# A change to a kernel

A Trainium2 kernel in raw Bass. Each change is traced through the code before it is run; then its result is given, and at the end why.

## The inputs

From the reference program:

~~~python
kernel_name = 'mk_metaformer_d4_conv_nchw128_r2_08458f'
~~~

The reference program's inputs, by name, type and shape:

~~~text
x: float32 [4, 64, 128, 128]
L0_conv_qkv_w: float32 [192, 64]
L0_conv_proj_w: float32 [64, 64]
L0_conv_proj_b: float32 [64]
L0_conv_bias_table: float32 [225, 4]
L0_ffn_gate_w: float32 [32, 64]
L0_ffn_gate_b: float32 [32]
L0_ffn_weight1: float32 [32, 65, 256]
L0_ffn_weight2: float32 [32, 257, 64]
L1_conv_gamma: float32 [64]
L1_conv_beta: float32 [64]
L1_conv_w_lbp: float32 [64, 64, 3, 3]
L1_conv_w_1x1: float32 [64, 64, 1, 1]
L1_conv_b_1x1: float32 [64]
L1_ffn_router_w: float32 [64, 8]
L1_ffn_router_b: float32 [8]
L1_ffn_expert_w: float32 [8, 64, 64]
L1_ffn_expert_b: float32 [8, 64]
L2_conv_kernel_td: float32 [64, 1, 9, 64]
L2_conv_kernel_dt: float32 [64, 1, 9, 64]
L2_conv_kernel_lr: float32 [64, 1, 9, 64]
L2_conv_kernel_rl: float32 [64, 1, 9, 64]
L2_ffn_gate_w: float32 [32, 64]
L2_ffn_gate_b: float32 [32]
L2_ffn_weight1: float32 [32, 65, 256]
L2_ffn_weight2: float32 [32, 257, 64]
L3_conv_w_d: float32 [4, 64, 1, 1, 1]
L3_conv_w_u: float32 [4, 64, 1, 3, 3]
L3_conv_w_r: float32 [4, 64, 1, 3, 3]
L3_conv_w_l: float32 [4, 64, 1, 3, 3]
L3_conv_bn_d: float32 [4, 4, 64]
L3_conv_bn_u: float32 [4, 4, 64]
L3_conv_bn_r: float32 [4, 4, 64]
L3_conv_bn_l: float32 [4, 4, 64]
L3_ffn_router_w: float32 [64, 8]
L3_ffn_router_b: float32 [8]
L3_ffn_expert_w: float32 [8, 64, 64]
L3_ffn_expert_b: float32 [8, 64]
~~~

## The kernel

This version passes the check below. Parts that the changes do not touch are left out, as marked.

~~~python
import numpy as np
import concourse.bass as bass
from concourse import mybir
from contextlib import ExitStack
FP32 = mybir.dt.float32
ALU = mybir.AluOpType
ACT = mybir.ActivationFunctionType
AX = mybir.AxisListType
B, C, H, W = 4, 64, 128, 128
S = H * W
class Link:
    def __init__(self, eng, sem):
        self.eng, self.sem, self.base, self.n = eng, sem, 0, 0
# ... lines 14 to 17 left out
    def mark(self, ins):
        ins.then_inc(self.sem, 1)
        self.n += 1
        return self.n
    def until(self, n):
        self.eng.wait_ge(self.sem, self.base + n)
    def enter(self, i, per_iteration):
        self.start, self.per = self.base + self.n, per_iteration
        self.base, self.n = self.start + i * per_iteration, 0
    def leave(self, iterations):
        assert self.n == self.per, (self.n, self.per)
        self.base, self.n = self.start + iterations * self.per, 0
class Arena:
# ... lines 31 to 36 left out
    def sb(self, name, shape, dt=FP32):
        return self.ctx.enter_context(self.nc.sbuf_tensor(f"{self.stage}_{name}", shape, dt))
    def ps(self, name, shape, dt=FP32):
        return self.ctx.enter_context(self.nc.psum_tensor(f"{self.stage}_{name}", shape, dt))
    def sem(self, name):
        self.sems.append(self.nc.alloc_semaphore(name=f"{self.stage}_{name}"))
        return self.sems[-1]
def eye(pool, link, m):
    link(pool.memset(m, 0.0))
    link(pool.affine_select(out=m, in_=m, compare_op=ALU.not_equal, fill=1.0, base=0,
                            pattern=[[-1, 128]], channel_multiplier=1))
# ... lines 48 to 69 left out
def stage_window_attention(nc, x, qkv_w, proj_w, proj_b, bias_table, tok):
    WS, NH, SHIFT = 8, 4, 4
    STEP = 4
    NSTEP = W // WS // STEP
    T = STEP * WS * WS
    STRIPS = H // WS
    NX = 4
# ... lines 77 to 96 left out
        bias = a.sb("bias", [128, 2, 2, NH, 64])
        cut = a.sb("cut", [128, 3, 64])
        xs = a.sb("xs", [128, NX, 8, 128])
# ... lines 100 to 102 left out
        qs = a.sb("qs", [128, STEP, 2, 64])
        ks = a.sb("ks", [128, NH, T])
        vs = a.sb("vs", [128, NSTEP, STEP, 128])
# ... lines 106 to 126 left out
        x_in = [a.sem(f"x_in{i}") for i in range(NX)]
# ... lines 128 to 156 left out
        stored = [a.sem(f"stored{i}") for i in range(2)]
# ... lines 158 to 564 left out
def stage_choice_ffn(nc, stage, tok, gate_w, gate_b, weight1, weight2):
    E, K, HID = 32, 8, 256
    TS = 8
    TILE = 128 * TS
    NT = S // TILE
    EPS = 1e-5
    POOL_SCALES = (1, 3)
    with ExitStack() as ctx:
# ... lines 573 to 585 left out
        xs = a.sb("xs", [128, B, TS, C])
# ... lines 587 to 592 left out
        at = a.sb("at", [128, K], U32)
# ... lines 594 to 600 left out
        rows = a.sb("rows", [128, K, C])
# ... lines 602 to 611 left out
        same = a.sb("same", [128, 2, K, 128])
# ... lines 613 to 620 left out
        pC = a.ps("pC", [128, 512])
# ... lines 622 to 631 left out
        x_in = [a.sem(f"x_in{i}") for i in range(B)]
# ... lines 633 to 669 left out
        def _(sp):
# ... lines 671 to 686 left out
        def _(pool):
# ... lines 688 to 723 left out
        def _(dve):
# ... lines 725 to 740 left out
            def scale(t, b, n):
# ... lines 742 to 794 left out
        def _(act):
# ... lines 796 to 809 left out
            def save_logits(t, b, n):
# ... lines 811 to 814 left out
                for m in range(2):
                    act.activation(out[:, m, :, :], pG[m][:, :].rearrange("q (j p) -> q j p", p=128), ACT.Identity,
                                   bias=gb[:, 0:1]).then_inc(logits_saved, 1)
# ... lines 818 to 836 left out
        def _(pe):
# ... lines 838 to 887 left out
            for j in range(K):
# ... lines 889 to 892 left out
                for k in range(j, K):
                    m = same_before[:, j % 2, :] if k == j else same[:, j % 2, k, :]
                    ins = pe.matmul(pB[:, k:k + 1], m, ones[:, 0:1], start=(j == 0 and k == 0), stop=(k == j),
                                    skip_group_check=True)
                ins.then_inc(summed, 1)
def stage_conv_bn(nc, tok, gamma, beta, w_lbp, w_1x1, b_1x1):
    TS = 8
    TILE = 128 * TS
    R, P2 = TILE // W, W // 2
    NT = S // TILE
    EPS_LN, EPS_BN = 1e-6, 1e-5
    POOL_SCALES = (1, 3)
    with ExitStack() as ctx:
# ... lines 906 to 910 left out
        bias = a.sb("bias", [128, 1, 2, C])
# ... lines 912 to 920 left out
        xs = a.sb("xs", [128, B, TS, C])
# ... lines 922 to 931 left out
        pC = [a.ps(f"pC{i}", [128, 512]) for i in range(2)]
# ... lines 933 to 941 left out
        x_in = [a.sem(f"x_in{i}") for i in range(B)]
# ... lines 943 to 960 left out
        conv_ready = a.sem("conv_ready")
        y_ready = a.sem("y_ready")
        mixed = a.sem("mixed")
        sum_ready = a.sem("sum_ready")
        stored = [a.sem(f"stored{i}") for i in range(2)]
# ... lines 966 to 968 left out
        def over_strips(eng, body, link=None, per=0):
# ... lines 970 to 986 left out
        def _(sp):
# ... lines 988 to 990 left out
            for p in range(2):
                part = slice(64 * p, 64 * p + 64)
# ... lines 993 to 1021 left out
        def _(pool):
# ... lines 1023 to 1037 left out
            for k in (0, 64, -64):
                link(pool.affine_select(out=halves[:, :], in_=halves[:, :], compare_op=ALU.not_equal, fill=0.5,
                                        base=k, pattern=[[-1, 128]], channel_multiplier=1))
# ... lines 1041 to 1062 left out
        def _(dve):
# ... lines 1064 to 1075 left out
            for m, pi, po, tap in parity_blocks(3, 1):
                rows, cols = slice(64 * pi, 64 * pi + 64), slice(64 * po, 64 * po + 64)
# ... lines 1078 to 1088 left out
            def scale(t, b, n):
# ... lines 1090 to 1114 left out
            def add_relu(b, i, n, par):
                dve.wait_ge(conv_ready, n + 3)
                dve.wait_ge(mixed, n + 1)
                dve.scalar_tensor_tensor(y[:, par, :, :].rearrange("p r w -> p (r w)"), pC[par][:, :], 0.0,
                                         u_flat(b, i), ALU.max, ALU.add).then_inc(y_ready, 1)
            def u_flat(b, i):
                return u[:, :, :, :].rearrange("p b r w -> p (b r w)")[:, bass.ds((b * H + i * R) * P2, R * P2)]
            def add_rest(n, par):
                dve.wait_ge(mixed, n + 3)
                dve.wait_ge(r_biased, n + 1)
                dve.wait_ge(stored[par], 8 * (n - par) + 16)
                dve.tensor_tensor(h[:, par, :, :].rearrange("p t c -> p (t c)"),
                                  xs[:, par, :, :].rearrange("p t c -> p (t c)"), pY[par][:, :], ALU.add).then_inc(sum_ready, 1)
# ... lines 1128 to 1132 left out
        def _(act):
# ... lines 1134 to 1138 left out
            def root(t, b, n):
                s = st[:, b, 1, :]
                act.wait_ge(var_ready, n + 3)
                act.activation(s, s, ACT.Sqrt, bias=eps[:, 0:1], scale=1.0 / C).then_inc(std_ready, 1)
            def save(t, b, n):
                act.wait_ge(h_turned, n + 5)
                dst = u[:, b, bass.ds(t * R, R), :].rearrange("q r (a j) -> q j r a", j=TS // 2)
# ... lines 1146 to 1149 left out
            act.activation(mv[:, 4:5], pC[1][:, 0:1], ACT.Sqrt, bias=eps[:, 1:2]).then_inc(bn_std, 1)
            act.wait_ge(bn_ready, 1)
            def normalise(b, i, n, par, top, bottom):
                act.wait_ge(conv_ready, n + 1)
                r0, r1 = int(top), R + 2 - int(bottom)
                kw = dict(bias=mv[:, 5:6], scale=mv[:, 4:5])
# ... lines 1156 to 1159 left out
                src = u[:, b, bass.ds(i * R + r0 - 1, r1 - r0), :]
                act.activation(xn[:, par, r0:r1, :], src, ACT.Identity, **kw)
                for p in range(2):
                    rows = slice(64 * p, 64 * p + 64)
# ... lines 1164 to 1170 left out
        def _(pe):
# ... lines 1172 to 1177 left out
            pe.transpose(pC[0][:, 0:128], w1_rows[:, :], ident[:, :]).then_inc(w_turned, 1)
# ... lines 1179 to 1181 left out
            pe.sem_inc(y_ready, 1)
            pe.sem_inc(mixed, 2)
            pe.sem_inc(conv_ready, 1)
# ... lines 1185 to 1192 left out
            for k in range(2):
                pe.wait_ge(mean_in, k + 1)
                pe.matmul(pC[k][:, 0:1], halves[:, :], mv[:, k:k + 1], start=True, stop=True).then_inc(mean_out, 1)
            def convolve(n, par):
                pe.wait_ge(xn_ready, n + 1)
                pe.wait_ge(y_ready, n + 1)
                for k in range(3):
                    for beside, src in enumerate((xn, xb)):
                        ins = pe.matmul(pC[par][:, :], wc[:, k, beside, :], src[:, par, k:k + R, :],
                                        start=(k == 0 and not beside), stop=(k == 2 and beside == 1))
                ins.then_inc(conv_ready, 1)
            def mix(n, par):
                pe.wait_ge(y_ready, n + 3)
# ... lines 1206 to 1212 left out
            with pe.Fori(0, B * NT // 2 - 1) as t:
# ... lines 1214 to 1226 left out
def since(eng, sem, value):
    if not isinstance(value, int) or value > 0:
        eng.wait_ge(sem, value)
def stage_top2_ffn(nc, stage, tok, router_w, router_b, expert_w, expert_b, gate_rows, rows=None, image=None):
    E = 8
    TS = 8
    J = 2 * TS
    TILE = 128 * TS
    NB = B * S // (2 * TILE)
    EPS = 1e-5
    BIG = 1e30
    XR = 6
    HR = 3
    with ExitStack() as ctx:
# ... lines 1241 to 1247 left out
        xs = a.sb("xs", [128, XR, 2, TS, C] if rows is None else [128, TS, C])
# ... lines 1249 to 1257 left out
        one = a.sb("one", [128, 2, J, E])
# ... lines 1259 to 1267 left out
        y = a.sb("y", [128, 2, 2, TS, C]) if rows is None else None
# ... lines 1269 to 1278 left out
        x_in = [a.sem(f"x_in{i}") for i in range(XR if rows is None else 1)]
# ... lines 1280 to 1302 left out
        y_ready = a.sem("y_ready")
        stored = [a.sem(f"stored{i}") for i in range(2)]
        block = ctx.enter_context(nc.Block())
        def over_beats(eng, body, link=None, per=0):
# ... lines 1307 to 1309 left out
            with eng.Fori(0, loops) as t:
# ... lines 1311 to 1316 left out
            for n in range(2 + 6 * loops, NB):
                body(Beat(n, n % 6, n // 6))
        def tokens(m):
# ... lines 1320 to 1326 stand in the diff
            return rows.rearrange("p c b w -> p (b w) c")[:, bass.ds(m.n * J + TS * i, TS), :]
        def y_of(m, i):
            v = y[:, m.k % 2, i, :, :] if rows is None else x_of(m, i)
            return v.rearrange("p (s q) c -> p q s c", s=2)
        @block.sync
        def _(sp):
# ... lines 1333 to 1335 left out
            sp.dma_start(rl, router_w[C - 1:C, :].rearrange("a e -> (a e)").partition_broadcast(128)).then_inc(w_in, 16)
            for q in range(4):
                two = expert_w[2 * q:2 * q + 2, :, :]
                sp.dma_start(ew[:, q, :], two.rearrange("a d c -> d a c")).then_inc(w_in, 16)
                sp.dma_start(el[:, q, :],
                             two[:, C - 1, :].partition_broadcast(C)).then_inc(w_in, 16)
            def load(m):
                since(sp, out_ready, 2 * (m - XR) + 2)
                sp.dma_start(xs[:, m % XR, :, :, :].rearrange("p a j c -> p a (j c)"),
# ... lines 1345 to 1351 stand in the diff
                             gs[:, m % 2, :]).then_inc(g_out[m % 2], 16)
            def spread_gates(m, i):
                sp.wait_ge(g_out[m % 2], 16 * (m // 2 + 1))
                for q in range(4):
                    since(sp, mixed, 8 * (m - 1) + 4 * i + q + 1)
                    src = gate_rows[m, 2 * q:2 * q + 2, 1024 * i:1024 * i + 1024]
                    sp.dma_start(z[:, i, q, :], src.partition_broadcast(C)).then_inc(g_in[i][q], 16)
            def store(m):
                if rows is None:
                    sp.wait_ge(y_ready, 2 * m + 2)
                    sp.dma_start(tokens(m), y[:, m % 2, :, :, :].rearrange("p a j c -> p a (j c)")).then_inc(stored[m % 2], 16)
                elif (m + 1) * J % W == 0:
# ... lines 1364 to 1371 stand in the diff
            sp.wait_ge(w_cut, 1)
            sp.dma_start(rw[126:127, 0:E], router_b.rearrange("(a e) -> a e", a=1)).then_inc(b_in, 16)
            sp.dma_start(ew[126:128, :, :], expert_b.rearrange("(q a) c -> a q c", a=2)).then_inc(b_in, 16)
            if rows is not None:
# ... lines 1376 to 1380 left out
            for n in range(NB):
                if rows is None and XR <= n + 4 < NB:
                    load(n + 4)
                if rows is not None and 2 * n + 7 < 2 * NB:
# ... lines 1385 to 1390 left out
                if rows is not None and 2 * n + 8 < 2 * NB:
# ... lines 1392 to 1394 left out
            store(NB - 1)
            if rows is None:
# ... lines 1397 to 1403 stand in the diff
            pool.memset(eps[:, :], EPS)
            pool.memset(rw[:, :], 0.0)
            pool.memset(h[:, :, :, :, :], 1.0)
            eye(pool, link, ident[:, :])
            pool.iota(order_i[:, :], pattern=[[-1, E]], base=E, channel_multiplier=0).then_inc(const_ready, 1)
            if rows is not None:
                def join(m):
                    for i in range(2):
                        pool.wait_ge(x_in[0], 32 * m.n + 16 * i + 16)
                        pool.tensor_tensor(x_of(m, i), x_of(m, i), xs[:, :, :], ALU.add).then_inc(joined, 1)
                over_beats(pool, join)
        @block.vector
        def _(dve):
# ... lines 1417 to 1424 left out
            def stats(m):
                if rows is None:
                    dve.wait_ge(x_in[m.k], m.q * 16 + 16)
# ... lines 1428 to 1498 left out
        def _(act):
            act.wait_ge(const_ready, 1)
            def root(m):
                act.wait_ge(var_ready, m.n + 1)
                act.activation(mom[:, 2, :], mom[:, 2, :], ACT.Sqrt, bias=eps[:, 0:1], scale=1.0 / C).then_inc(std_ready, 1)
            def normalise(m, i):
# ... lines 1505 to 1507 left out
                for j in range(TS):
                    at = slice(TS * i + j, TS * i + j + 1)
                    ins = act.activation(h[:, i, j, 0:C - 1, :], bcast(x[:, j, 0:C - 1], C - 1, 2), ACT.Identity,
                                         bias=nm[:, m.k % 2, at], scale=sd[:, m.k % 2, at])
# ... lines 1512 to 1532 left out
            def finish(m, i):
# ... lines 1534 to 1537 left out
                act.activation(y_of(m, i), pY[i][:, :].rearrange("p (q s c) -> p q s c", q=4, s=2),
                               ACT.Copy).then_inc(y_ready, 1)
# ... lines 1540 to 1579 left out
        def _(pe):
# ... lines 1581 to 1655 left out
def stage_sweeps(nc, tok, kernels):
    TS = 8
    TILE = 128 * TS
    R, P2 = TILE // W, W // 2
    NT = S // TILE
    KW = 9
    PAD = 2
    EPS = 1e-6
    STEPS = H - 1
    BL = 8
    NB = W // BL
    POOL_SCALES = (1, 3)
    with ExitStack() as ctx:
# ... lines 1669 to 1675 left out
        xs = a.sb("xs", [128, B, TS, C])
# ... lines 1677 to 1680 left out
        row = [[a.sb(f"row{p}{c}", [128, 2, P2 + 2 * PAD]) for c in range(2)] for p in range(2)]
# ... lines 1682 to 1685 left out
        pC = [a.ps(f"pC{i}", [128, 512]) for i in range(2)]
# ... lines 1687 to 1694 left out
        x_in = [a.sem(f"x_in{i}") for i in range(B)]
# ... lines 1696 to 1706 left out
        conv_ready = [a.sem(f"conv_ready{c}") for c in range(2)]
# ... lines 1708 to 1715 left out
        stored = [a.sem(f"stored{i}") for i in range(2)]
# ... lines 1717 to 1725 left out
        def over_steps(eng, sweep, body):
            g0 = sweep * STEPS
            par0 = FIRST[sweep]
            def at(t, k):
# ... lines 1730 to 1755 left out
        def _(sp):
# ... lines 1757 to 1766 left out
            def load(w0, buf):
                for c in range(2):
                    for m in range(2):
                        sp.dma_start(xw[:, buf, c, m, :, :], block_rows(c, w0)[:, m, :, :]).then_inc(w_loaded[buf], 16)
            def store(i, w0, buf):
                for c in range(2):
                    sp.wait_ge(added[c], BL * (i + 1) + 1)
                    for m in range(2):
                        sp.dma_start(block_rows(c, w0)[:, m, :, :], xw[:, buf, c, m, :, :]).then_inc(stored[buf], 16)
            load(W - BL, 0)
            load(W - 2 * BL, 1)
            with sp.Fori(0, NB // 2 - 1) as t:
                for buf in range(2):
                    w0 = t * (-2 * BL) + (W - BL * (1 + buf))
                    w2 = t * (-2 * BL) + (W - BL * (3 + buf))
                    store(2 * t + buf, w0, buf)
                    sp.wait_ge(stored[buf], 64 * (t + 1))
# ... lines 1784 to 1786 left out
            for buf in range(2):
                sp.wait_ge(stored[buf], 64 * NB // 2)
        @block.gpsimd
        def _(pool):
# ... lines 1791 to 1807 left out
            def center(t, b, n):
                pool.wait_ge(mean_ready, n + 1)
                pool.wait_ge(h_turned, n + 1)
                pool.tensor_tensor(h[:, b, :, :], xs[:, b, :, :], bcast(st[:, b, 0, :], TS), ALU.subtract).then_inc(centered, 1)
# ... lines 1812 to 1818 left out
        def _(dve):
            link = Link(dve, dve_done)
            dve.wait_ge(const_ready, 1)
            for s in range(4):
# ... lines 1823 to 1830 left out
                for m, pi, po, tap in parity_blocks(KW, KW // 2):
                    rows, cols = slice(64 * pi, 64 * pi + 64), slice(64 * po, 64 * po + 64)
# ... lines 1833 to 1835 left out
            def total(t, b, n):
                dve.wait_ge(x_in[b], 16 * (t + 1))
                dve.tensor_reduce(st[:, b, 0, :], xs[:, b, :, :], AX.X, ALU.add).then_inc(total_ready, 1)
# ... lines 1839 to 1844 left out
            def scale(t, b, n):
# ... lines 1846 to 1852 left out
            def make(sweep, c, i, g, par, r=None):
                dve.wait_ge(conv_ready[c], g)
# ... lines 1855 to 1862 left out
            for sweep in range(3):
                if sweep != 1:
                    for c in range(2):
# ... lines 1866 to 1868 left out
                        dve.tensor_copy(row[0][c][:, :, PAD:PAD + P2], line(sweep, c, 0 if sweep == 0 else (0, 0))).then_inc(row_ready[c], 1)
                over_steps(dve, sweep, lambda i, g, par: [make(sweep, c, i, g, par) for c in range(2)])
                if sweep == 1:
                    for c in range(2):
                        dve.wait_ge(saved[c], 2 * STEPS + 2)
                    def move(n, k):
                        dve.wait_ge(taken, n + 1)
                        lo = exchange(n, 0, 1)
                        dve.tensor_copy(exchange(n, 1, 0), lo).then_inc(moved, 1)
# ... lines 1878 to 1880 left out
            def add(c, r, s, buf):
                dve.wait_ge(turned[c], r + 1)
                dve.tensor_tensor(xw[:, buf, c, :, BL - 1 - s, :], xw[:, buf, c, :, BL - 1 - s, :],
                                  pT[c][:, 0:128].rearrange("q (m c) -> q m c", m=2), ALU.add).then_inc(added[c], 1)
            def last(i, buf, first):
# ... lines 1886 to 1894 left out
            over_blocks(dve, last)
        @block.scalar
        def _(act):
# ... lines 1898 to 1902 left out
            def root(t, b, n):
                s = st[:, b, 1, :]
                act.wait_ge(var_ready, n + 3)
                act.activation(s, s, ACT.Sqrt, bias=eps[:, 0:1], scale=1.0 / C).then_inc(std_ready, 1)
            def save(t, b, n):
                act.wait_ge(h_turned, n + 5)
                dst = y[:, b, bass.ds(t * R, R), :].rearrange("q r (a j) -> q j r a", j=TS // 2)
                act.activation(dst, pH[b % 2][:, :].rearrange("q (j r a) -> q j r a", j=TS // 2, r=R),
                               ACT.Copy).then_inc(u_saved, 1)
            pipelined(act, NT, [(root, 1), (square, 2), (save, -1)])
            def save_row(sweep, c, i, g, par, firsts):
                act.wait_ge(row_ready[c], g + firsts)
                act.activation(line(sweep, c, i), row[par][c][:, :, PAD:PAD + P2], ACT.Copy).then_inc(saved[c], 1)
            for sweep in range(3):
                firsts = 2 if sweep == 2 else 1
                over_steps(act, sweep, lambda i, g, par: [save_row(sweep, c, i, g, par, firsts) for c in range(2)])
                if sweep == 1:
# ... lines 1920 to 1928 left out
                    with act.Fori(0, CHUNKS // 2 - 1) as t:
# ... lines 1930 to 1935 left out
            def pack(i, buf, first):
                for s in range(BL):
                    r, par = BL * i + s, (FIRST[3] + s) % 2
                    for c in range(2):
# ... lines 1940 to 1942 left out
                        act.activation(packed[par][c][:, :, :], row[par][c][:, :, PAD:PAD + P2],
# ... lines 1944 to 1946 left out
        def _(pe):
# ... lines 1948 to 1969 left out
            def conv(sweep, c, g, par, firsts):
                pe.wait_ge(row_ready[c], g - 1 + firsts)
                for m in range(5):
                    ins = pe.matmul(pC[c][:, 0:2 * P2], wc[:, sweep, m, :], row[1 - par][c][:, :, m:m + P2],
                                    start=(m == 0), stop=(m == 4))
                ins.then_inc(conv_ready[c], 1)
            for sweep in range(3):
                firsts = 2 if sweep == 2 else 1
                over_steps(pe, sweep, lambda i, g, par: [conv(sweep, c, g, par, firsts) for c in range(2)])
# ... lines 1979 to 1983 left out
            def last(i, buf, first):
                for s in range(BL + 1):
                    if s < BL and not (first and s == 0):
                        for c in range(2):
                            conv(3, c, 3 * STEPS + BL * i + s, (FIRST[3] + s) % 2, 2)
                    if s > 0:
# ... lines 1990 to 2033 stand in the diff
        x_in = [a.sem(f"x_in{i}") for i in range(B)]
        total_ready = a.sem("total_ready")
        mean_ready = a.sem("mean_ready")
        inverted = a.sem("inverted")
        centered = a.sem("centered")
        squared = a.sem("squared")
# ... lines 2040 to 2084 stand in the diff
            for s in relu_ready:
# ... lines 2086 to 2106 stand in the diff
            pool.sem_inc(var_ready, 2)
            def center(t, b, n):
                pool.wait_ge(mean_ready, n + 1)
                pool.wait_ge(y_ready, n + 1)
# ... lines 2111 to 2131 stand in the diff
            dve.wait_ge(bn_std, 1)
            link(dve.reciprocal(var, var))
            link(dve.tensor_tensor(gam, gam, var, ALU.mult))
            link(dve.tensor_tensor(mean, mean, gam, ALU.mult))
# ... lines 2136 to 2142 stand in the diff
            def mean(t, b, n):
                dve.wait_ge(total_ready, n + 1)
                dve.tensor_scalar(st[:, b, 0, :], st[:, b, 0, :], 1.0 / C, None, ALU.mult).then_inc(mean_ready, 1)
# ... lines 2146 to 2148 left out
            def scale(t, b, n):
                s = st[:, b, 1, :]
                dve.wait_ge(std_ready, n + 1)
                dve.reciprocal(s, s).then_inc(inverted, 1)
                dve.wait_ge(inverted, n + 1)
# ... lines 2154 to 2201 stand in the diff
                act.wait_ge(centered, n + 5)
                act.wait_ge(var_ready, n + 1)
                act.activation(sq[:, b % 2, :, :], h[:, b, :, :], ACT.Square).then_inc(squared, 1)
            def root(t, b, n):
                s = st[:, b, 1, :]
                act.wait_ge(var_ready, n + 3)
# ... lines 2208 to 2246 stand in the diff
    gate_rows = nc.dram_tensor("gate_rows", (32, 8, 2048), FP32, kind="Internal").ap()
    stage_window_attention(nc, p["x"], p["L0_conv_qkv_w"], p["L0_conv_proj_w"], p["L0_conv_proj_b"],
                           p["L0_conv_bias_table"], tok)
    stage_choice_ffn(nc, "c0", tok, *(p["L0_ffn_" + n] for n in ("gate_w", "gate_b", "weight1", "weight2")))
    stage_conv_bn(nc, tok, *(p["L1_conv_" + n] for n in ("gamma", "beta", "w_lbp", "w_1x1", "b_1x1")))
# ... lines 2252 to 2260 stand in the diff
    import numpy as _np
    import concourse.bacc as _bacc
    from concourse import mybir as _mybir
# ... lines 2264 to 2266 left out
    for name, value in inputs.items():
        a = _np.ascontiguousarray(value)
        arrays[f"in_{name}"] = a
        params[name] = nc.dram_tensor(f"in_{name}", a.shape, _mybir.dt.from_np(a.dtype), kind="ExternalInput").ap()
    out = nc.dram_tensor("out", (B, C, H, W), _mybir.dt.float32, kind="ExternalOutput").ap()
# ... lines 2272 to 2274 left out
~~~

## The check

Each version is built for the chip and then run in the instruction-level simulator with its race detector on. The run must end, and the outputs must be finite and agree with the reference within bounds. A version can fail by a data race, a semaphore race, a deadlock, NaN or inf, wrong values, a read of memory that it has not written, or a refusal by the build. The simulator fills memory that was never written with NaN and refuses most reads of bytes that still belong to an earlier tile.

## Change 1, to the kernel above

~~~diff
--- before.py
+++ after.py
@@ -1320,7 +1320,8 @@
             return tok[m * 2 * TILE:(m + 1) * 2 * TILE, :].rearrange("(a p j) c -> p a (j c)", a=2, j=TS)
         def tokens_of_columns(t):
             b, w0 = t * TS // W, t * TS % W
-            return tok[b * S:(b + 1) * S, :].rearrange("(h w) c -> h w c", h=H)[:, w0:w0 + TS, :]
+            v = tok[b * S:(b + 1) * S, :].rearrange("(r s w) c -> s r w c", s=2, w=W)
+            return v[:, :, w0:w0 + TS, :].rearrange("s r t c -> s r (t c)")
         def x_of(m, i):
             if rows is None:
                 return xs[:, m.k, i, :, :]
@@ -1345,7 +1346,7 @@
                              tokens(m)).then_inc(x_in[m % XR], 16)
             def load_columns(t):
                 since(sp, joined, t)
-                sp.dma_start(xs[:, :, :], tokens_of_columns(t)).then_inc(x_in[0], 16)
+                sp.dma_start(xs[:, :, :].rearrange("p t c -> p (t c)"), tokens_of_columns(t)).then_inc(x_in[0], 16)
             def keep_gates(m):
                 sp.wait_ge(gs_saved, m + 1)
                 sp.dma_start(gate_rows[m, :, :].rearrange("e (j p) -> (e j) p", p=128),
@@ -1364,8 +1365,10 @@
                     b = m * J // W
                     sp.wait_ge(y_ready, 2 * m + 2)
                     for cs in (slice(16 * i, 16 * i + 16) for i in range(4)):
-                        dst = image[b:b + 1, cs, :, :].rearrange("a c h w -> h (a c) w")
-                        sp.dma_start(dst, rows[:, cs, b:b + 1, :].rearrange("p c a w -> p c (a w)")).then_inc(stored[0], 16)
+                        dst = image[b:b + 1, cs, :, :].rearrange("a c (r s) w -> s r (a c) w", s=2)
+                        for s in range(2):
+                            src = rows[H // 2 * s:H // 2 * (s + 1), cs, b:b + 1, :].rearrange("p c a w -> p c (a w)")
+                            sp.dma_start(dst[s], src).then_inc(stored[0], 16)
             if rows is None:
                 for m in range(XR):
                     load(m)
@@ -1397,7 +1400,7 @@
                 for i in range(2):
                     sp.wait_ge(stored[i], 16 * (NB // 2))
             else:
-                sp.wait_ge(stored[0], 16 * 4 * B)
+                sp.wait_ge(stored[0], 16 * 8 * B)
         @block.gpsimd
         def _(pool):
             link = Link(pool, pool_done)
@@ -1990,44 +1993,48 @@
                         for c in range(2):
                             turn_out(c, BL * i + s - 1, (FIRST[3] + s - 1) % 2)
             over_blocks(pe, last)
-def stage_spread(nc, tok, w_d, w_dirs, bns, y):
+def stage_spread(nc, tok, w_d, w_dirs, bns, y, windows):
     IT = 4
     NC = 4
     TS = 8
     NT = W // TS
+    NV = 3 * IT
+    SLOTS = 3
+    R = H // 2
     EPS_LN, EPS_BN = 1e-6, 1e-3
     SHIFTS = [H // 2 ** (IT - i) for i in range(IT)]
-    UP = [(2, -s, 0) for s in SHIFTS]
-    RIGHT = [(4, 0, s) for s in SHIFTS]
-    LEFT = [(8, 0, -s) for s in SHIFTS]
-    CONVS = UP + RIGHT + LEFT
-    NP = 9 * len(CONVS) + 8 * IT
-    SC, BI = 9 * len(CONVS), 9 * len(CONVS) + 4 * IT
+    SC, BI, NP = 0, 4 * IT, 8 * IT
+    ITS = 4 * IT
+    GROUPS = C // NC
     with ExitStack() as ctx:
         a = Arena(nc, ctx, "sp")
         eps = a.sb("eps", [128, 2])
         par = a.sb("par", [128, C, NP])
         roll = a.sb("roll", [128, IT, 128])
-        diag = a.sb("diag", [128, IT + 2, 3, 128])
-        cur = a.sb("cur", [128, NC, NP])
-        work = a.sb("work", [128, 7168])
+        work = a.sb("work", [128, 6144])
+        bands = a.sb("bands", [128, 2 * SLOTS * NC * 4 * R])
+        taps = a.sb("taps", [C, 3, IT, 9])
         st = a.sb("st", [128, B, 2, TS])
         xs = work[:, 0:2048].rearrange("p (n t c) -> p n t c", n=B, t=TS)
         h = work[:, 2048:4096].rearrange("p (n t c) -> p n t c", n=B, t=TS)
         sq = work[:, 4096:5120].rearrange("p (n t c) -> p n t c", n=2, t=TS)
-        x = work[:, 0:2048].rearrange("p (q n) -> p q n", q=NC)
-        rel = work[:, 2048:4096].rearrange("p (q n) -> p q n", q=NC)
-        band = work[:, 4096:7168].rearrange("p (q n k m) -> p q n k m", q=NC, n=2, k=3)
+        x = [work[:, 2048 * k:2048 * k + 2048].rearrange("p (q n) -> p q n", q=NC) for k in range(2)]
+        rel = work[:, 4096:6144].rearrange("p (q n) -> p q n", q=NC)
+        hankel, band = (bands[:, SLOTS * NC * 4 * R * k:SLOTS * NC * 4 * R * (k + 1)].rearrange(
+            "p (s n) -> p s n", s=SLOTS) for k in range(2))
+        vs = bands[0:C + 1, :].rearrange("c (d i k m) -> c d i k m", d=3, i=IT, k=4)
         raw = y[:, :, :, :].rearrange("p c b w -> p (c b w)")
-        NW9 = IT * C * 9
-        raw_w = [raw[:, NW9 * d:NW9 * (d + 1)] for d in range(3)]
-        raw_bn = raw[:, 3 * NW9:3 * NW9 + 4 * IT * 4 * C].rearrange("p (d i k c) -> p d i k c", d=4, i=IT, k=4)
-        raw_d = raw[:, 3 * NW9 + 16 * IT * C:3 * NW9 + 17 * IT * C].rearrange("p (i c) -> p i c", i=IT)
+        raw_bn = raw[:, 0:16 * IT * C].rearrange("p (d i k c) -> p d i k c", d=4, i=IT, k=4)
+        raw_d = raw[:, 16 * IT * C:17 * IT * C].rearrange("p (i c) -> p i c", i=IT)
         pC = [a.ps(f"pC{i}", [128, 512]) for i in range(NC)]
         pool_done = a.sem("pool_done")
         dve_done = a.sem("dve_done")
         const_ready = a.sem("const_ready")
         p_in = a.sem("p_in")
+        taps_in = a.sem("taps_in")
+        vs_clear = a.sem("vs_clear")
+        vs_ready = a.sem("vs_ready")
+        v_out = a.sem("v_out")
         bn_var = a.sem("bn_var")
         bn_std = a.sem("bn_std")
         par_ready = a.sem("par_ready")
@@ -2040,45 +2047,67 @@
         var_ready = a.sem("var_ready")
         std_ready = a.sem("std_ready")
         y_ready = a.sem("y_ready")
-        cur_ready = a.sem("cur_ready")
-        band_ready = [a.sem(f"band_ready{i}") for i in range(NC)]
+        band_in = [a.sem(f"band_in{i}") for i in range(SLOTS)]
+        turn_due = a.sem("turn_due")
+        band_ready = [a.sem(f"band_ready{i}") for i in range(SLOTS)]
         x_ready = [a.sem(f"x_ready{i}") for i in range(NC)]
         conv_ready = [a.sem(f"conv_ready{i}") for i in range(NC)]
         relu_ready = [a.sem(f"relu_ready{i}") for i in range(NC)]
         block = ctx.enter_context(nc.Block())
-        ITS = 4 * IT
-        GROUPS = C // NC
         def tokens(b, t):
-            v = tok[b * S:b * S + S, :].rearrange("(h w) c -> h w c", h=H)
-            return v[:, bass.ds(t * TS, TS), :].rearrange("h t c -> h (t c)")
+            v = tok[b * S:b * S + S, :].rearrange("(r s w) c -> s r w c", r=R, s=2)
+            return v[:, :, bass.ds(t * TS, TS), :].rearrange("s r t c -> s r (t c)")
         def columns(n, b, t):
             v = y[:, :, bass.ds(b, 1), bass.ds(TS * t, TS)]
             return v.rearrange("p c a w -> p (a w) c")
         def channel(g, q):
             return y[:, bass.ds(NC * g + q, 1), :, :].rearrange("p a b w -> p (a b w)")
-        def spans(dil, kw, roll_w):
-            d, s = dil * (kw - 1), roll_w % W
-            lo, hi, cut = max(0, -d), min(W, W - d), W - d - s
-            return [(p, q, (p + d + s) % W) for p, q in ((lo, min(hi, cut)), (max(lo, cut), hi)) if p < q]
-        def dve_adds(i):
-            return 0 if i >= IT else 2 if i > 0 else NC
-        def add(eng, g, i, q):
-            src = x[:, q, :] if i > 0 else channel(g, q)
-            out = x[:, q, :] if i < ITS - 1 else channel(g, q)
-            return eng.tensor_tensor(out, src, rel[:, q, :], ALU.add)
+        def x_before(g, i, q):
+            return channel(g, q) if i == 0 else x[(i // IT) % 2][:, q, :]
+        def row_parts(j):
+            return [(0, R)] if j >= IT else [(0, R - SHIFTS[j] // 2), (R - SHIFTS[j] // 2, R)]
+        def bands_before(slot, j):
+            return 16 * sum(2 * len(row_parts(k)) for k in range(j) if k % SLOTS == slot)
+        def spans(j, step):
+            n = (32, 16, 8)[j // IT]
+            s = (0, SHIFTS[j % IT] // 8, -(SHIFTS[j % IT] // 16))[j // IT]
+            lo, hi = max(0, -step), min(n, n - step)
+            cut = n - (step + s) % n if (step + s) % n else n
+            if (step + s) < 0 and -(step + s) < n:
+                cut = -(step + s)
+            parts = [(p, e) for p, e in ((lo, min(hi, cut)), (max(lo, cut), hi)) if p < e]
+            return n, [(p, e, (p + step + s) % n) for p, e in parts]
         @block.sync
         def _(sp):
             for d in range(3):
-                sp.dma_start(raw_w[d], w_dirs[d].rearrange("i c a k m -> (i c a k m)").partition_broadcast(128)).then_inc(p_in, 16)
+                sp.dma_start(taps[:, d, :, :], w_dirs[d].rearrange("i c a k m -> c i (a k m)")).then_inc(taps_in, 16)
             for d in range(4):
                 sp.dma_start(raw_bn[:, d, :, :, :].rearrange("p i k c -> p (i k c)"),
                              bns[d].rearrange("i k c -> (i k c)").partition_broadcast(128)).then_inc(p_in, 16)
             sp.dma_start(raw_d[:, :, :].rearrange("p i c -> p (i c)"),
                          w_d.rearrange("i c a k m -> (i c a k m)").partition_broadcast(128)).then_inc(p_in, 16)
+            sp.wait_ge(vs_ready, 1)
+            sp.dma_start(windows.rearrange("v c k m -> c v (k m)"),
+                         vs[:, :, :, :, :].rearrange("c d i k m -> c (d i) (k m)")).then_inc(v_out, 16)
             with sp.Fori(0, NT) as t:
                 for b in range(B):
                     sp.wait_ge(centered, B * t + b + 1)
                     sp.dma_start(xs[:, b, :, :].rearrange("p t c -> p (t c)"), tokens(b, t)).then_inc(x_in[b], 16)
+            def load_band(g, j):
+                slot = j % SLOTS
+                for q in range(2):
+                    for lo, hi in row_parts(j):
+                        row = (lo + (SHIFTS[j] // 2 if j < IT else 0)) % R
+                        at = ((j * (C + 1) + NC * g) * 4 + q) * 2 * R + row
+                        src = bass.AP(windows.tensor, at, [[1, hi - lo], [2 * R, 4 * NC], [1, R]])
+                        sp.dma_start(hankel[R * q + lo:R * q + hi, slot, :].rearrange("p (k m) -> p k m", m=R),
+                                     src).then_inc(band_in[slot], 16)
+            sp.wait_ge(v_out, 16)
+            for g in range(GROUPS):
+                for j in range(NV):
+                    if NV * g + j >= SLOTS:
+                        sp.wait_ge(band_ready[j % SLOTS], (NV * g + j) // SLOTS)
+                    load_band(g, j)
         @block.gpsimd
         def _(pool):
             link = Link(pool, pool_done)
@@ -2086,21 +2115,19 @@
                 pool.sem_inc(s, 1)
             for s in x_ready:
                 pool.sem_inc(s, 1)
+            for s in conv_ready:
+                pool.sem_inc(s, SLOTS)
             pool.memset(eps[:, 0:1], EPS_LN)
             pool.memset(eps[:, 1:2], EPS_BN)
+            pool.memset(bands[0:C + 1, :], 0.0).then_inc(vs_clear, 1)
             link(pool.memset(roll[:, :, :], 0.0))
-            link(pool.memset(diag[:, :, :, :], 0.0))
             def set_diagonal(m, c0, c1, k):
                 link(pool.affine_select(out=m[:, c0:c1], in_=m[:, c0:c1], compare_op=ALU.not_equal, fill=1.0,
                                         base=-c0 - k, pattern=[[-1, c1 - c0]], channel_multiplier=1))
             for i, s in enumerate(SHIFTS):
-                for k in (s, s - H):
-                    set_diagonal(roll[:, i, :], 0, H, k)
-            for i, (dil, s) in enumerate([(d, s) for d, s, _ in UP] + [(RIGHT[0][0], 0), (LEFT[0][0], 0)]):
-                for kh in range(3):
-                    e = dil * (kh - 1)
-                    for k in {e + s, e + s + H if s else e}:
-                        set_diagonal(diag[:, i, kh, :], max(0, -e), min(H, H - e), k)
+                for c0 in (0, R):
+                    set_diagonal(roll[:, i, :], c0, c0 + R - s // 2, s // 2)
+                    set_diagonal(roll[:, i, :], c0 + R - s // 2, c0 + R, s // 2 - R)
             pool.sem_inc(const_ready, 1)
             pool.sem_inc(centered, 4)
             pool.sem_inc(y_ready, 4)
@@ -2111,21 +2138,34 @@
                 pool.tensor_tensor(h[:, b, :, :], xs[:, b, :, :], bcast(st[:, b, 0, :], TS),
                                    ALU.subtract).then_inc(centered, 1)
             pipelined(pool, NT, [(center, 3)])
-            pool.wait_ge(y_ready, B * NT + 4)
+            def turn_over(g, j):
+                slot, n = j % SLOTS, 4 * R if j == 2 * IT else 3 * R
+                pool.wait_ge(band_in[slot], g * bands_before(slot, NV) + bands_before(slot, j + 1))
+                for q in range(NC):
+                    pool.wait_ge(conv_ready[q], ITS * g + j + 1 + (IT if j >= SLOTS else 0))
+                pool.sem_inc(turn_due, 1)
+                src, dst = (v[:, slot, :].rearrange("p (q n) -> p q n", q=NC) for v in (hankel, band))
+                pool.tensor_copy(dst[:, :, 0:n], src[:, :, 0:n][:, :, ::-1]).then_inc(band_ready[slot], 1)
             with pool.Fori(0, GROUPS) as g:
-                for i in range(ITS):
-                    for q in range(dve_adds(i), NC):
-                        pool.wait_ge(relu_ready[q], ITS * g + i + 2)
-                        add(pool, g, i, q).then_inc(x_ready[q], 1)
+                for j in range(NV):
+                    turn_over(g, j)
         @block.vector
         def _(dve):
             link = Link(dve, dve_done)
-            dve.wait_ge(p_in, 16 * 8)
-            taps = par[:, :, 0:SC].rearrange("p c (d i k) -> p d i c k", d=3, i=IT)
+            dve.wait_ge(vs_clear, 1)
+            dve.wait_ge(taps_in, 16 * 3)
             for d in range(3):
-                w = raw_w[d].rearrange("p (i c k) -> p i c k", i=IT, c=C)
-                for i in range(IT):
-                    dve.tensor_copy(taps[:, d, i, :, :], w[:, i, :, :])
+                dil = (1, 2, 4)[d]
+                i0 = 1 if d == 2 else 0
+                for kh in range(3):
+                    at = R - 1 + dil * (kh - 1)
+                    w = taps[:, d, :, 3 * kh:3 * kh + 3]
+                    dve.tensor_copy(vs[0:C, d, i0:IT, 0:3, at], w[:, i0:IT, :])
+                    ins = dve.tensor_copy(vs[0:C, d, i0:IT, 3, at], w[:, i0:IT, 0])
+                    if d == 2:
+                        ins = dve.tensor_copy(vs[0:C, d, 0, 1:4, at], w[:, 0, :])
+            ins.then_inc(vs_ready, 1)
+            dve.wait_ge(p_in, 16 * 5)
             scale_v = par[:, :, SC:BI].rearrange("p c (d i) -> p d i c", d=4)
             bias_v = par[:, :, BI:NP].rearrange("p c (d i) -> p d i c", d=4)
             gam, bet, mean, var = (raw_bn[:, :, :, k, :] for k in range(4))
@@ -2136,7 +2176,7 @@
             link(dve.tensor_tensor(bet, bet, mean, ALU.subtract))
             link(dve.tensor_scalar(bias_v, bet, 2.0, None, ALU.mult))
             link(dve.tensor_scalar(scale_v, gam, 2.0, None, ALU.mult))
-            link(dve.tensor_tensor(scale_v[:, 0, :, :], scale_v[:, 0, :, :], raw_d, ALU.mult))
+            dve.tensor_tensor(scale_v[:, 0, :, :], scale_v[:, 0, :, :], raw_d, ALU.mult).then_inc(par_ready, 1)
             def total(t, b, n):
                 dve.wait_ge(x_in[b], 16 * (t + 1))
                 dve.tensor_reduce(st[:, b, 0, :], xs[:, b, :, :], AX.X, ALU.add).then_inc(total_ready, 1)
@@ -2154,48 +2194,31 @@
                 dve.tensor_tensor(columns(n, b, t), h[:, b, :, :], bcast(s, TS), ALU.mult).then_inc(y_ready, 1)
             pipelined(dve, NT, [(total, 3), (variance, 1), (mean, 3), (scale, 0)])
             dve.wait_ge(y_ready, B * NT + 4)
-            def build(q, i, g):
-                conv = i - IT
-                d, n = (conv if conv < IT else IT + (conv - IT) // IT), i % 2
-                if i > IT + 1:
-                    dve.wait_ge(conv_ready[q], ITS * g + i - 1)
-                written = []
-                for kh in range(3):
-                    for kw in range(3):
-                        m = band[:, q, n, kw, :]
-                        tap = 9 * conv + 3 * kh + kw
-                        w = cur[:, q, tap:tap + 1]
-                        if kh > 0:
-                            link.until(written[3 * kh - 3 + kw])
-                            ins = dve.scalar_tensor_tensor(m, diag[:, d, kh, :], w, m, ALU.mult, ALU.add)
-                        else:
-                            ins = dve.tensor_scalar(m, diag[:, d, kh, :], w, None, ALU.mult)
-                        if kh < 2:
-                            written.append(link.mark(ins))
-                ins.then_inc(band_ready[q], 1)
-            PER = 6 * NC * 3 * IT
-            start = link.base + link.n
+            def add(g, i, q):
+                old, new = x_before(g, i, q), x[((i + 1) // IT) % 2][:, q, :] if i < ITS - 1 else channel(g, q)
+                if i % IT < IT - 1:
+                    return dve.tensor_tensor(new, old, rel[:, q, :], ALU.add)
+                was = {IT - 1: "p (b m s k) -> p s b k m", 2 * IT - 1: "p (b k m s) -> p s b k m",
+                       3 * IT - 1: "p (b k m s) -> p s b k m", 4 * IT - 1: "p (b s k m) -> p s b k m"}[i]
+                now = {IT - 1: "p (b s k m) -> p s b k m", 2 * IT - 1: "p (b s k m) -> p s b k m",
+                       3 * IT - 1: "p (b s k m) -> p s b k m", 4 * IT - 1: "p (b m s k) -> p s b k m"}[i]
+                groups, low = {IT - 1: (B, 2), 2 * IT - 1: (2 * B, 2), 3 * IT - 1: (2 * B, 4), 4 * IT - 1: (B, 8)}[i]
+                src, inc = (v.rearrange(was, b=groups, s=2, k=low) for v in (old, rel[:, q, :]))
+                dst = new.rearrange(now, b=groups, s=2, k=low)
+                for here in range(2):
+                    for there in range(2):
+                        p, o = slice(R * here, R * here + R), slice(R * there, R * there + R)
+                        ins = dve.tensor_tensor(dst[o, here], src[p, there], inc[p, there], ALU.add)
+                return ins
             with dve.Fori(0, GROUPS) as g:
-                link.base, link.n = start + g * PER, 0
-                for q in range(NC):
-                    dve.wait_ge(relu_ready[q], ITS * g + 1)
-                    dve.tensor_copy(cur[:, q, :], par[:, bass.ds(NC * g + q, 1), :].rearrange(
-                        "p a n -> p (a n)")).then_inc(cur_ready, 1)
-                dve.wait_ge(cur_ready, NC * g + NC)
-                for i in range(IT):
-                    for q in range(dve_adds(i)):
+                for i in range(ITS):
+                    for q in range(NC):
                         dve.wait_ge(relu_ready[q], ITS * g + i + 2)
-                        add(dve, g, i, q).then_inc(x_ready[q], 1)
-                    build(i, IT, g)
-                for i in range(IT + 1, ITS):
-                    for q in range(NC):
-                        build(q, i, g)
-                assert link.n == PER
-            link.base, link.n = start + GROUPS * PER, 0
+                        add(g, i, q).then_inc(x_ready[q], 1)
         @block.scalar
         def _(act):
             act.wait_ge(const_ready, 1)
-            act.wait_ge(p_in, 16 * 8)
+            act.wait_ge(p_in, 16 * 5)
             var = raw_bn[:, :, :, 3, :]
             act.activation(var, var, ACT.Sqrt, bias=eps[:, 1:2]).then_inc(bn_std, 1)
             def square(t, b, n):
@@ -2208,39 +2231,84 @@
                 act.activation(s, s, ACT.Sqrt, bias=eps[:, 0:1], scale=1.0 / C).then_inc(std_ready, 1)
             pipelined(act, NT, [(root, 1), (square, 2)])
             act.wait_ge(y_ready, B * NT + 4)
-            with act.Fori(0, GROUPS) as g:
-                act.wait_ge(cur_ready, NC * g + NC)
+            act.wait_ge(par_ready, 1)
+            for g in range(GROUPS):
                 for i in range(ITS):
                     for q in range(NC):
-                        act.wait_ge(conv_ready[q], ITS * g + i + 1)
+                        act.wait_ge(conv_ready[q], ITS * g + i + 1 + SLOTS)
                         if i == 0:
                             act.wait_ge(x_ready[q], ITS * g + 1)
-                        act.activation(rel[:, q, :], pC[q][:, :], ACT.Relu, bias=cur[:, q, BI + i:BI + i + 1],
-                                       scale=cur[:, q, SC + i:SC + i + 1]).then_inc(relu_ready[q], 1)
+                        c = NC * g + q
+                        act.activation(rel[:, q, :], pC[q][:, :], ACT.Relu, bias=par[:, c, BI + i:BI + i + 1],
+                                       scale=par[:, c, SC + i:SC + i + 1]).then_inc(relu_ready[q], 1)
         @block.tensor
         def _(pe):
             pe.wait_ge(const_ready, 1)
             pe.wait_ge(y_ready, B * NT + 4)
+            def band_of(q, j):
+                return band[:, j % SLOTS, 4 * R * q:4 * R * (q + 1)]
+            def product(q, j, v, rows, to, weights, part, **flags):
+                n, (lo, hi, at) = part
+                out = pC[q][to, :].rearrange("p (a n) -> p a n", n=n)
+                cols = v[rows, :].rearrange("p (a n) -> p a n", n=n)
+                return pe.matmul(out[:, :, lo:hi], band_of(q, j)[rows, weights], cols[:, :, at:at + hi - lo],
+                                 skip_group_check=True, **flags)
+            whole, low, high = slice(0, 128), slice(0, R), slice(R, 128)
+            def ready(g, i, q):
+                j = i - IT
+                pe.wait_ge(x_ready[q], ITS * g + i + 1)
+                pe.wait_ge(band_ready[j % SLOTS], NV // SLOTS * g + j // SLOTS + 1)
+            def centre(g, i, q):
+                j = i - IT
+                n, parts = spans(j, 0)
+                for k, part in enumerate(parts):
+                    product(q, j, x[(i // IT) % 2][:, q, :], whole, whole, slice(R, 3 * R), (n, part), start=(k == 0), stop=False)
+            def edge(i, q, step):
+                j = i - IT
+                rows, to = (high, low) if step < 0 else (low, high)
+                n, parts = spans(j, step)
+                last = []
+                for k, part in enumerate(parts):
+                    last.append((j, x[(i // IT) % 2][:, q, :], rows, to, slice(0, R), (n, part)))
+                return last
+            def conv_pair(g, i, qs):
+                for q in qs:
+                    ready(g, i, q)
+                    centre(g, i, q)
+                for steps in ((-1, 1), (1, -1)):
+                    lists = [edge(i, q, d) for q, d in zip(qs, steps)]
+                    most = max(len(v) for v in lists)
+                    for k in range(most):
+                        for q, d, v in zip(qs, steps, lists):
+                            if k < len(v):
+                                final = steps == (1, -1) and k == len(v) - 1
+                                ins = product(q, *v[k], start=False, stop=final)
+                                if final:
+                                    ins.then_inc(conv_ready[q], 1)
+            def conv_across(g, i, q):
+                j, v = i - IT, x[(i // IT) % 2][:, q, :]
+                ready(g, i, q)
+                here, there = slice(0, 128), slice(128, 256)
+                product(q, j, v, whole, whole, here, (8, (0, 7, 0)), start=True, stop=False)
+                product(q, j, v, low, whole, here, (8, (7, 8, 7)), start=False, stop=False)
+                product(q, j, v, high, whole, there, (8, (0, 1, 7)), start=False, stop=False)
+                product(q, j, v, whole, whole, there, (8, (1, 8, 0)), start=False, stop=True).then_inc(conv_ready[q], 1)
             with pe.Fori(0, GROUPS) as g:
-                for i in range(ITS):
+                for i in range(IT):
                     for q in range(NC):
                         if i == 0:
                             pe.wait_ge(relu_ready[q], ITS * g + 1)
                         else:
                             pe.wait_ge(x_ready[q], ITS * g + i + 1)
-                        if i < IT:
-                            pe.matmul(pC[q][:, :], roll[:, i, :], x[:, q, :] if i > 0 else channel(g, q), start=True,
-                                      stop=True).then_inc(conv_ready[q], 1)
-                            continue
-                        pe.wait_ge(band_ready[q], 3 * IT * g + i - IT + 1)
-                        dil, _, s = CONVS[i - IT]
-                        xq = x[:, q, :].rearrange("p (b w) -> p b w", b=B)
-                        out = pC[q][:, :].rearrange("p (b w) -> p b w", b=B)
-                        jobs = [(kw, *piece) for kw in (1, 0, 2) for piece in spans(dil, kw, s)]
-                        for n, (kw, lo, hi, at) in enumerate(jobs):
-                            ins = pe.matmul(out[:, :, lo:hi], band[:, q, i % 2, kw, :], xq[:, :, at:at + hi - lo],
-                                            start=(n == 0), stop=(n == len(jobs) - 1), skip_group_check=True)
-                        ins.then_inc(conv_ready[q], 1)
+                        pe.matmul(pC[q][:, :], roll[:, i, :], x_before(g, i, q), start=True,
+                                  stop=True).then_inc(conv_ready[q], 1)
+                for i in range(IT, ITS):
+                    if i == 3 * IT:
+                        for q in range(NC):
+                            conv_across(g, i, q)
+                    else:
+                        for k in range(0, NC, 2):
+                            conv_pair(g, i, (k, k + 1))
 def build_program(nc, p, out):
     PICKS = 4 * 32 * 8
     tok = nc.dram_tensor("tokens", (B * S + PICKS, C), FP32, kind="Internal").ap()
@@ -2252,9 +2320,10 @@
     stage_top2_ffn(nc, "t1", tok, *(p["L1_ffn_" + n] for n in ("router_w", "router_b", "expert_w", "expert_b")), gate_rows)
     stage_sweeps(nc, tok, [p["L2_conv_kernel_" + n] for n in ("td", "dt", "lr", "rl")])
     stage_choice_ffn(nc, "c2", tok, *(p["L2_ffn_" + n] for n in ("gate_w", "gate_b", "weight1", "weight2")))
+    windows = nc.dram_tensor("windows", (12, C + 1, 4, H), FP32, kind="Internal").ap()
     with nc.sbuf_tensor("passes", [128, C, B, W], FP32) as passes:
         stage_spread(nc, tok, p["L3_conv_w_d"], [p["L3_conv_w_" + n] for n in "url"],
-                     [p["L3_conv_bn_" + n] for n in "durl"], passes)
+                     [p["L3_conv_bn_" + n] for n in "durl"], passes, windows)
         stage_top2_ffn(nc, "t3", tok, *(p["L3_ffn_" + n] for n in ("router_w", "router_b", "expert_w", "expert_b")), gate_rows,
                        rows=passes[:, :, :, :], image=out)
 def kernel(**inputs):
~~~

### Trace

1. Hunks in order.
 - `stage_top2_ffn`: the token view becomes `s r (t c)`. The image store splits into 8 DMAs per batch, and its final wait becomes `16 * 8 * B`.
 - `stage_spread` buffers: `diag`, `cur` and `raw_w` go. `bands` [128, 6144], `taps`, `vs`, DRAM `windows`, two `x` buffers and a smaller `par` and `work` come.
 - Semaphores: `taps_in, vs_clear, vs_ready, v_out, band_in, turn_due, band_ready` (3 slots), and `conv_ready` starts at 3.
 - Engines: SP loads bands; Pool reverses them (`turn_over`); DVE takes all adds and four layout swaps; ACT is unrolled and reads `par`; PE uses half-array products.

2. Token DMA shapes: destination [128, 512], source [2, 64, 512]. Is unequal rank accepted? The kept line `sp.dma_start(ew[:, q, :], two.rearrange("a d c -> d a c"))` writes a [64, 2, 64] source, and `ew[126:128, :, :]` takes a [2, 4, 64] source, so `ew[:, q, :]` is [128, 64]. The same form is already used. Partition = 64s + r for row h = 2r + s.

3. Image store: `dst[s]` is [64, 16, 128] and `src` is `rows[64s:64s+64, cs, ...]`, also [64, 16, 128]. There are 4·2 DMAs for each of 4 batches, so 512 = `16 * 8 * B`.

4. Roll: SHIFTS = 8, 16, 32, 64. `base=-c0-k` fills where p = column + s/2, and for the last s/2 columns p = column + s/2 − 64. Both stay in one half, which equals a row roll by an even s.

5. Windows. `vs` has m = 6144/48 = 128. Pool clears partitions 0..64, and DVE waits `vs_clear` and `taps_in` 48 (three DMAs). It writes at 63 + dil·(kh−1), at most 67. The last copy increments `vs_ready`, then SP writes all of `windows` [12, 65, 4, 128]. Partition 64 is the zero row. The extreme read is j=11, g=15, q=1: its sixteenth block is block 0 of row 64, and the element index is at most 63+63 = 126. This stays inside and written. The overlay of `hankel` and `band` on `vs` is closed by `sp.wait_ge(v_out, 16)`; Pool's writes follow `band_in`, which follows that wait.

6. Band algebra. `hankel[p, m] = v[row + m]`; reversed, it is nonzero at row = m' + e. With row = (p + s/2) % 64 for UP, p = m' + e − s/2, matching the old diagonal with its zero border. Low partitions reversed over 3R give taps 2, 1, 0; high ones (one block on) give 0, 2, 1. `centre` takes blocks 1 and 2: low→low tap 1, low→high tap 0, high→low tap 2, high→high tap 1. Edges use block 0: high→low tap 0, low→high tap 2. These are right for a half bit worth one dilation.

7. Layout swaps. At i=3 the half bit goes from h0 to w bit 1 (dilation 2, n=32). At i=7 it goes to w bit 2 (n=16), and at i=11 to w bit 3 (n=8). At i=15 `(b s k m)` with k=8 returns h0 to the partitions and w = 16m+8s+k. Row dilations 1, 2, 4 in r are 2, 4, 8 in h. Each operand has three free dims (b, k, m), which fits the three 3-D patterns. Both inputs start on one partition.

8. `spans` samples. UP step −1: (1, 32, at 0). RIGHT s=1 step 0: (0,15,1), (15,16,0). LEFT s=−1 step −1: (1,2,7), (2,8,0). LEFT step +1: (0,7,0). All agree with the old `(p + d + s) % W`.

9. LEFT shift 8 is half of 16, so j=8 goes to `conv_across` with 4R reversed. Low rows hold t2,t1,t0,0 and high rows 0,t2,t1,t0. For output half 0, t2 is at m, t1 at m−1 high, t0 at m−1 low (m≥1). For half 1, t1 is at m low, t2 at m high (m≤6), t0 at m−1 high, wrapping to 7. The four products cover just these. Product 1 clears the bank's bits; column m=7 is first written by product 2 with clear bits, so it overwrites.

10. Do adjacent PE writes collide? Products 2 (rows 0..63) and 3 (rows 64..127) both write all partitions of `pC[q]`. The Trainium skill's PSUM page says that different row tiles writing one bank and quadrant together can collide. Column sets differ, but that does not help on silicon. The same tensor engine issues both, and matmuls start and complete in program order; whether the race detector models overlapped row tiles is not printed. In `conv_pair`, interleaving gives concurrent products separate banks or separate output halves. This stays a real hardware concern, uncertain as a detector failure.

11. Slot reuse. `turn_over` for j≥3 waits j+5: conv i=j+1 gives j+2, plus 3. For j<3 it waits 16g+j+1: conv 13+j of group g−1 gives 16g+j−2+3. Trip g=0, j=0 waits 1 against 3. SP waits `(12g+j)//3` turns before refilling; PE waits `4g + j//3 + 1`. `band_in[0]`: 4+4+2+2 DMAs, 192 per group, all of one load before the next starts. No wait can be met by another load, and no cycle appears. `turn_due` has no printed waiter.

12. Compute chain. `x_ready` and `relu_ready` start at 1. PE at i waits for i adds; ACT waits `i+1+SLOTS`; DVE waits `i+2`. `rel` is rewritten only after its add; ACT at i=0 waits `x_ready`. x[1] written at i=3 was last read by the add at i=15 of the previous group, complete through `x_ready`. DVE reading its own earlier x is ordered through x_ready, PE, ACT.

13. Parameters: `p_in` has 4+1 DMAs, so 80. `raw_d` is read on DVE before the scale writes `y`; ACT gets `par` through `par_ready`. Dropped waits on `cur_ready` go with `cur`. `work` aliases are reused after `y_ready` reaches `B * NT + 4`.

14. Space: y 131072 + work 24576 + bands 24576 + par 8192 + roll 2048 and small tiles is about 191 KB, well under 208 KiB. The Pool copy reads SBUF with step −1; the Trainium skill does not call a negative step illegal and measures one on VectorE.

15. Weighing: values, counts and aliases close. The riskiest access is `conv_across`'s pair of row-tile writes to one bank, closed only by program order on the tensor queue; next is the overlay, closed by `sp.wait_ge(v_out, 16)`. A pass is forecast, with a bank conflict as the main alternative.

Verdict before the run: it passes the check (chance of passing: 73 in 100).

### Result

The version failed with a data race.

~~~text
PsumBankConflict: PSUM bank conflict (core 0): PE WRITE(sp_pC0) and the earlier PE WRITE(sp_pC0) both use PSUM bank 0, partitions 0-31, and nothing orders them: the earlier instruction is PE instruction #14635 and engine PE is only synchronized with PE instructions through #14620. PSUM collision: two Tensor Engine matmuls from different row tiles (stationary operands at SBUF partitions 0 and 64, tiling mode 64x128) write the same PSUM bank quadrant (partitions 0-127 and 0-127) without ordering. The PE array runs different row tiles of one tiling mode concurrently; on trn2 this is NRT error 1004 (PSUM_COLLISION) at 4 or more fp32 columns per matmul and silently wrong sums at 1-2 columns.
Prior Instruction I-20093 :  PE Matmult out=[dt.float32@sp_pC0_set+7:[[512, 128], [8, 64]]] in=[dt.float32@sp_work_set+2055:[[6144, 64], [8, 64]], dt.float32@sp_bands_set+5120:[[6144, 64], [1, 128]]] start_tensor_calc=False stop_tensor_calc=False tile_size=(64, 128) tile_position=(0, 0) 
Current Instruction I-20094 :  PE Matmult out=[dt.float32@sp_pC0_set:[[512, 128], [8, 64]]] in=[dt.float32@sp_work_set+395271:[[6144, 64], [8, 64]], dt.float32@sp_bands_set+398464:[[6144, 64], [1, 128]]] start_tensor_calc=False stop_tensor_calc=False tile_size=(64, 128) tile_position=(64, 0) 
~~~

## Trying a fix

Step 10 already found this fault. Prior I-20093 is its product 2 (column 7, work offset 2055, position (0, 0)). Current I-20094 is product 3 (column 0, offset 395271 = 64 * 6144 + 2055, position (64, 0)). Program order is insufficient; product 3 must wait for product 2's completion.

~~~diff
--- before.py
+++ after.py
@@ -2053,4 +2053,5 @@
         x_ready = [a.sem(f"x_ready{i}") for i in range(NC)]
         conv_ready = [a.sem(f"conv_ready{i}") for i in range(NC)]
+        low_done = a.sem("low_done")
         relu_ready = [a.sem(f"relu_ready{i}") for i in range(NC)]
         block = ctx.enter_context(nc.Block())
@@ -2291,5 +2292,6 @@
                 here, there = slice(0, 128), slice(128, 256)
                 product(q, j, v, whole, whole, here, (8, (0, 7, 0)), start=True, stop=False)
-                product(q, j, v, low, whole, here, (8, (7, 8, 7)), start=False, stop=False)
+                product(q, j, v, low, whole, here, (8, (7, 8, 7)), start=False, stop=False).then_inc(low_done, 1)
+                pe.wait_ge(low_done, NC * g + q + 1)
                 product(q, j, v, high, whole, there, (8, (0, 1, 7)), start=False, stop=False)
                 product(q, j, v, whole, whole, there, (8, (1, 8, 0)), start=False, stop=True).then_inc(conv_ready[q], 1)
~~~

Each group calls `conv_across` once per q, so product 2 brings `low_done` to `NC * g + q + 1` before product 3 may start. No later increment precedes that wait. In `conv_pair` the two edges of one bank write separate halves, and whole-array products use another tiling mode, so they need nothing. The extra semaphore is a small risk; the larger one is a second fault later in the stage, such as values or slot reuse. Chance of passing: 80 in 100.

The patched version passed the check.

The run confirms that a completion wait between products 2 and 3 clears the bank conflict and that no second fault fails the check; the patched version was not run on a chip. This cures the fault: `low_done` makes the order real at the four calls per group where it is needed. It gives up the overlap of those two row tiles, and the tensor queue waits there. The half-row edges of `conv_pair` need no mending.

## Why change 1 failed

The deciding rule is in both the message and the Trainium skill's PSUM page: different row tiles may not access one bank and quadrant at the same time, and software must order them. Before the change every product of `stage_spread` contracted all 128 partitions, as in `band[:, q, i % 2, kw, :]`, so it had no row tiles to overlap.

A chip would be harmed too: the skill page measured error 1004 at 4 or more fp32 columns. This pair was not run on one.

The trace in hindsight. Step 10 found the exact pair and then let it go. It set "matmuls start and complete in program order" against the collision. Starting in order does not prevent overlap: the Trainium skill's tensor engine page shows row tiles starting about 4 ns apart.

It also left open "whether the race detector models overlapped row tiles"; the result shows that it does, and that it reports the PSUM bank conflict as a data race. The slices `low`, `high` and `whole` in two adjacent calls, with no wait between them, were enough to decide it.

Step 15 repeated the error with "closed only by program order on the tensor queue", and so ranked a fault present on every trip of i = 12 below a pass. Step 10's test of `conv_pair` was sound: interleaved edges use separate banks or separate output halves, and the patched version keeps them. The overlay that step 15 ranked next is also unchanged there, and the patched version passed with it.

To carry over. When a matmul is split into products on different row tiles of the array in one tiling mode, such as rows 0 to 63 and 64 to 127, check that products from different row tiles, neighbouring or not, write different PSUM banks or different quadrants, or that a wait for the completion of the earlier one or an explicit drain comes before the later one; program order on the tensor queue does not separate them.
